# A change to a kernel

A Trainium2 kernel in Tile for eight cores. Each change is traced through the code before it is run; then its result is given, and at the end why.

## The inputs

From the reference program:

~~~python
kernel_name = 'mk_prb_d1_jaxref_r4_7d77a6'
~~~

The reference program's inputs, by name, type and shape, before any split over the cores:

~~~text
L0_attn_queries: bfloat16 [4, 1024, 256]
L0_attn_Wq: bfloat16 [256, 1024]
L0_attn_Wkv: bfloat16 [256, 2048]
L0_attn_Wout: bfloat16 [1024, 256]
L0_attn_bout: bfloat16 [256]
L0_ffn_w_gate: bfloat16 [704, 256]
L0_ffn_w_up: bfloat16 [704, 256]
L0_ffn_w_down: bfloat16 [256, 704]
~~~

## The kernel

This version passes the check below. Parts that the changes do not touch are left out, as marked.

~~~python
import numpy as np
from concourse import bass, mybir
from concourse.libnrt import (
    PhysicalAddress,
    get_dma_mask_from_physical,
    logical_to_physical_core_id,
)
from concourse.masks import make_identity
BF = mybir.dt.bfloat16
F32 = mybir.dt.float32
ALU = mybir.AluOpType
ACT = mybir.ActivationFunctionType
AX = mybir.AxisListType
ENG = mybir.EngineType
NTOK = 1024
HALF = 512
NP = 4
NKT = 8
RN22 = float(2.0**22)
SIXTH = float((1.0 + 2.0**-21) / 6.0)
GUARD_MID = float(127 << 23)
GUARD_DEV = float(96 << 23)
T0 = 16.9
ORDER = (
    117, 118, 110, 1, 6, 132, 112, 97, 4, 10, 17, 46, 125, 43, 2, 33, 12, 61, 45, 25, 26, 27, 28, 47, 135, 126,
    21, 22, 23, 24, 122, 19, 7, 9, 0, 5, 87, 3, 44, 111, 73, 15, 119, 8, 18, 14, 35, 36, 37, 38, 39, 40, 41, 42,
    29, 76, 11, 13, 98, 89, 16, 140, 141, 75, 85, 78, 50, 51, 52, 53, 31, 20, 91, 34, 48, 49, 32, 99, 65, 66, 67,
    68, 62, 60, 116, 104, 113, 54, 55, 56, 57, 64, 30, 100, 101, 102, 103, 138, 139, 114, 115, 120, 121, 133, 134,
    58, 63, 106, 107, 108, 109, 129, 80, 59, 79, 74, 130, 131, 69, 70, 71, 72, 86, 92, 123, 124, 77, 81, 82, 83,
    84, 105, 93, 94, 95, 96, 127, 128, 136, 137, 88, 90
)
DUE = (
    ((0, 1, 4, 5, 6, 7), -43.5),
    ((20, 21, 22, 25, 26, 27), -4.5),
    ((46, 47, 48), 11.5),
    ((55, 56, 57, 60, 61, 62), 1.0),
    ((63, 64, 65, 66, 67, 68, 71), -30.0),
    ((73, 74, 75, 76, 77, 78, 79, 80, 83), -0.5),
    ((98, 99, 100), -4.5),
    ((104, 105, 106, 109, 110, 111), -53.5),
    ((132, 133, 134, 135, 136, 137, 140), 56.5),
    ((143, 144, 145), -20.0),
    ((148, 149, 150), -12.5),
    ((151, 152, 153, 154, 155, 156, 157, 158, 161), 15.0),
    ((180, 181, 182, 183, 184, 185, 188), 3.5),
    ((193, 194, 195), 117.5),
    ((213, 214, 215, 216, 217, 218, 221), 74.0),
    ((224, 225, 226), -40.5),
    ((241, 242, 243, 244, 245, 246, 249), -25.0),
    ((252, 253, 254), -29.0),
    ((312,), 87.0),
)
ON = (
)
def input_shard_spec():
    return {
        "L0_attn_queries": (("core_a", "core_b"), None, None),
        "L0_ffn_w_gate": (("core_a", "core_b", "hbm"), None),
        "L0_ffn_w_up": (("core_a", "core_b", "hbm"), None),
        "L0_ffn_w_down": (("core_a", "core_b", "hbm"), None),
    }
def _rope_tables():
    inv = 1.0 / 10000.0 ** (np.arange(0, 32, 2, dtype=np.float32) / np.float32(32))
    ang = np.arange(NTOK, dtype=np.float32)[:, None] * inv[None, :].astype(np.float32)
    cos, sin = np.cos(ang).astype(np.float32), np.sin(ang).astype(np.float32)
    c = np.ones((64, NTOK), np.float32)
    s = np.zeros((64, NTOK), np.float32)
    c[0:32:2], c[1:32:2] = cos.T, cos.T
    s[0:32:2], s[1:32:2] = -sin.T, sin.T
    tab = np.stack([np.concatenate([c, c]), np.concatenate([s, s])], axis=1)
    return tab
class Op:
    def __init__(self, eng, cost, fn, deps=(), bg=None, lat=0.2, ring=None):
        self.eng, self.cost, self.fn, self.deps, self.bg, self.lat, self.ring = eng, cost, fn, list(deps), bg, lat, ring
        self.costs = eng if isinstance(eng, dict) else {"DVE": cost, "ACT": cost - 0.1} if eng == "any" else {eng: cost}
        self.end = None
        self.after = []
        self.readers = []
class Planner:
    def __init__(self, t0, rings):
        self.t = {e: t0 for e in ("PE", "DVE", "ACT", "Pool", "SP")}
        self.rings = {k: [[] for _ in range(n)] for k, n in rings.items()}
        self.fill, self.smm, self.pend = [], [], []
    def add(self, *a, **k):
        op = Op(*a, **k)
        (self.smm if op.ring == "s" else self.fill if op.eng == "PE" else self.pend).append(op)
        return op
    def ready(self, op, eng):
        t = self.t[eng]
        for d in op.deps:
            if d.end is None:
                return None
            t = max(t, d.end + (d.lat if d.eng_used != eng or eng != "PE" else 0))
        if op.ring:
            for d in self.rings[op.ring][0]:
                if d.end is None:
                    return None
                t = max(t, d.end + 0.1)
        if any(d.end is None for d in op.after):
            return None
        return t
    def emit(self, op, eng, start):
        if op.ring:
            r = self.rings[op.ring]
            r.pop(0)
            r.append(op.readers)
        op.eng_used = eng
        op.end = start + op.costs[eng]
        self.t[eng] = op.end
        op.fn(eng)
    def pick(self, eng):
        best = None
        bgs = None
        for op in self.pend:
            if eng not in op.costs:
                continue
            t = self.ready(op, eng)
            if t is None:
                continue
            if len(op.costs) > 1:
                t += 0.25 if eng == "ACT" else op.costs[eng] - min(op.costs.values())
            if op.bg is None:
                if best is None or t < best[0]:
                    best = (t, op)
            else:
                key = (max(t, self.t[eng] + 0.05), op.bg)
                if bgs is None or key < bgs[0]:
                    bgs = (key, op, t)
        if bgs and (best is None or bgs[2] + 0.5 * bgs[1].costs[eng] < best[0]):
            return bgs[2], bgs[1]
        return best
    def pick_pe(self):
        c = None
        for i, op in enumerate(self.fill[: self.window]):
            t = self.ready(op, "PE")
            if t is not None and (c is None or t + self.skip * i < c[2]):
                c = (t, op, t + self.skip * i)
        if self.smm:
            t = self.ready(self.smm[0], "PE")
            if t is not None and (c is None or t <= c[0] + self.s_bias):
                return t, self.smm[0]
        return c and c[:2]
    def keep_busy(self, t):
        a, r = self.t["PE"], self.rings["m"]
        n = int((t - a - 0.25) / 0.22)
        if n > 0 and all(d.end is not None and d.end <= a for slot in r for d in slot):
            r.pop(0)
            r.append([])
            self.idle(n)
    def run(self):
        while self.fill or self.smm or self.pend:
            c = []
            p = self.pick_pe()
            if p:
                c.append((p[0], 1, "PE", p[1]))
            for i, e in enumerate(("DVE", "ACT", "Pool", "SP")):
                p = self.pick(e)
                if p:
# ... lines 159 to 162 left out
            if self.smm and op is self.smm[0]:
                self.smm.remove(op)
                self.emit(op, eng, t + (0 if self.last_s else 0.2))
                self.last_s = True
            else:
                (self.fill if eng == "PE" else self.pend).remove(op)
                if eng == "PE":
                    self.last_s = False
                self.emit(op, eng, t)
def kernel(tc, ins, outs):
# ... lines 173 to 184 left out
    with ExitStack() as es:
        const = es.enter_context(tc.sbuf_pool(name="const", bufs=1))
        small = es.enter_context(tc.sbuf_pool(name="small", bufs=3))
        rope = es.enter_context(tc.sbuf_pool(name="rope", bufs=4))
        ptp = es.enter_context(tc.sbuf_pool(name="pt", bufs=2))
        ffn = es.enter_context(tc.sbuf_pool(name="ffn", bufs=2))
        ffn1 = es.enter_context(tc.sbuf_pool(name="ffn1", bufs=1))
        dram = es.enter_context(tc.tile_pool(name="dram", bufs=1, space=bass.MemoryType.DRAM))
        psS = es.enter_context(tc.psum_pool(name="psS", bufs=3))
        psM = es.enter_context(tc.psum_pool(name="psM", bufs=2))
        xt = const.tile([128, 8, 256], BF, name="xt")
        wq = const.tile([128, 2, 512], BF, name="wq")
        wk = const.tile([128, 2, 512], BF, name="wk")
        wv = const.tile([128, 2, 512], BF, name="wv")
        tab = const.tile([128, 2, NTOK], BF, name="tab")
        wf = const.tile([128, 3, 176], BF, name="wf")
        bo = const.tile([128, 256], BF, name="bo")
        wo = const.tile([128, 2, 4, 256], BF, name="wo")
        def load_x(eng, t, n, sel):
            eng.dma_start(
                out=xt[:, t : t + n, :],
                in_=x_in[0, bass.ds(sel * HALF + (t % 4) * 128, n * 128), :].rearrange("(t p) d -> p t d", p=128),
            )
        wcols = lambda w, o: w[:, bass.ds(hh * 512 + o, 512)].rearrange("(c p) n -> p c n", p=128)
        with tc.manual_schedule(engines={ENG.SP, ENG.Activation}):
            eps = const.tile([128, 1], F32, name="eps")
            nc.vector.memset(eps[:], 1e-5)
            zeros = const.tile([128, 512], BF, name="zeros")
            nc.vector.memset(zeros[:], 0.0)
            load_x(nc.sync, 0, 2, oth)
            load_x(nc.scalar, 2, 2, oth)
            warm = const.tile([128, 1], F32, name="warm")
            nc.scalar.activation(out=warm[:], in_=eps[:], func=ACT.Sqrt)
            nc.sync.dma_start(out=wk[:], in_=wcols(wkv_in, 0))
            nc.sync.dma_start(out=wq[:], in_=wcols(wq_in, 0))
            nc.sync.dma_start(out=tab[:, :, 0:512], in_=table[:, :, bass.ds(oth * HALF, HALF)])
            load_x(nc.sync, 4, 4, hh)
            nc.scalar.dma_start(out=wv[:], in_=wcols(wkv_in, 1024))
            nc.sync.dma_start(out=tab[:, :, 512:1024], in_=table[:, :, bass.ds(hh * HALF, HALF)])
            for i, w in enumerate((wg_in, wu_in, wd_in)):
                nc.sync.dma_start(out=wf[:, i, :], in_=w[:, :].flatten().rearrange("(p f) -> p f", p=128))
            nc.sync.dma_start(out=bo[:], in_=bo_in[None, :].broadcast_to((128, 256)))
            nc.sync.dma_start(out=wo[:, 0], in_=wo_in[bass.ds(hh * 512, 512), :].rearrange("(c p) n -> p c n", p=128))
            nc.sync.dma_start(out=wo[:, 1], in_=wo_in[bass.ds(oth * 512, 512), :].rearrange("(c p) n -> p c n", p=128))
        ident = const.tile([128, 128], BF, name="ident")
        make_identity(nc, ident[:])
        V = const.tile([128, NKT, 8, 65], BF, name="V")
        nc.gpsimd.memset(V[:, :, :, 64:65], 1.0)
        ones = const.tile([128, 1], BF, name="ones")
        nc.gpsimd.memset(ones[:], 1.0)
        fin = [const.tile([128, w], BF, name=f"fin{b}") for b, w in enumerate((512, 256, 260))]
        every = [const.tile([128, 8, w], BF, name=f"every{b}") for b, w in enumerate((512, 256))]
        last = [const.tile([64, 8, 260], BF, name=f"last{i}") for i in range(2)]
        nc.gpsimd.memset(fin[2][:, 256:260], 0.0)
        wqs = const.tile([128, 2, 128], BF, name="wqs")
        wks = const.tile([128, 2, 128], BF, name="wks")
        def swap_cols(eng, dst, src):
            a, b_ = (t.rearrange("p c (n two) -> p c n two", two=2) for t in (src, dst))
            for j in range(2):
                eng.tensor_copy(out=b_[:, :, :, j], in_=a[:, :, :, 1 - j])
        swap_cols(nc.gpsimd, wks[:], wk[:, :, 0:128])
        swap_cols(nc.gpsimd, wqs[:], wq[:, :, 0:128])
        mv = const.tile([128, 8, 2], F32, name="mv")
        rstd = const.tile([128, 8], F32, name="rstd")
        nb = const.tile([128, 8], F32, name="nb")
        xn = const.tile([128, 8, 256], BF, name="xn")
        xnT = const.tile([128, 2, NTOK], BF, name="xnT")
        def ln_stats(ts):
            sts = []
            for t in ts:
                sts.append(small.tile([128, 6], F32, name=f"st{t % 4}"))
                nc.vector.bn_stats(out=sts[-1][:], in_=xt[:, t, :])
            for t, st in zip(ts, sts):
                nc.vector.bn_aggr(out=mv[:, t, :], in_=st[:])
        def ln_rstd(b, neg):
            bs = slice(b * 4, b * 4 + 4)
            sd = small.tile([128, 4], F32, name="sd")
            nc.scalar.activation(out=sd[:], in_=mv[:, bs, 1], func=ACT.Sqrt, bias=eps[:])
            nc.vector.reciprocal(out=rstd[:, bs], in_=sd[:])
            if neg:
                nc.vector.scalar_tensor_tensor(out=nb[:, bs], in0=mv[:, bs, 0], scalar=-1.0, in1=rstd[:, bs], op0=ALU.mult, op1=ALU.mult)
        def ln_xn(t, eng):
            if eng is nc.scalar:
                nc.scalar.activation(out=xn[:, t, :], in_=xt[:, t, :], func=ACT.Identity, scale=rstd[:, t : t + 1], bias=nb[:, t : t + 1])
            else:
                eng.tensor_scalar(
                    out=xn[:, t, :], in0=xt[:, t, :], scalar1=mv[:, t, 0:1], scalar2=rstd[:, t : t + 1],
                    op0=ALU.subtract, op1=ALU.mult,
                )
        def job_xT(tp, act):
            ps = psM.tile([128, 2, 2, 128], BF, name="m", tag="m")
            for i in range(2):
                for c in range(2):
                    nc.tensor.transpose(out=ps[:, c, i, :], in_=xn[:, tp * 2 + i, c * 128 : c * 128 + 128], identity=ident[:])
            (nc.scalar.copy if act else nc.vector.tensor_copy)(
                out=xnT[:, :, tp * 256 : tp * 256 + 256], in_=ps[:].rearrange("p c i q -> p c (i q)")
            )
        pl = Planner(T0, {"m": 2, "s": 3})
        pl.window, pl.s_bias, pl.skip, pl.last_s = 57, -0.05, 0.01, False
        add = pl.add
        def idle(n):
            ps = mtile([128, 512], F32)
            for _ in range(n):
                nc.tensor.matmul(ps[:], lhsT=zeros[:, 0:128], rhs=zeros[:], start=True, stop=True)
        pl.idle = idle
        E = {"DVE": nc.vector, "ACT": nc.scalar, "Pool": nc.gpsimd, "SP": nc.sync}
        def copy(eng, out, in_):
            (nc.scalar.copy if eng == "ACT" else nc.vector.tensor_copy)(out=out, in_=in_)
        def mtile(shape, dt):
            return psM.tile(shape, dt, name="m", tag="m")
        QT = const.tile([128, NP, NTOK], BF, name="QT")
        KT = const.tile([128, NP, NTOK], BF, name="KT")
        done = {}
        def proj(ps, w, sl):
            for c in range(2):
                nc.tensor.matmul(ps, lhsT=w[:, c, :], rhs=xnT[:, c, sl], start=c == 0, stop=c == 1)
        def qk0(name, w, ws, dst, qb, deps):
            sl = slice(qb * 512, qb * 512 + 512)
            d = {}
            def mm(i, m):
                def f(_):
                    d["ps", i] = mtile([128, 512], F32)
                    proj(d["ps", i][:], m, sl)
                return f
            def t1(_):
                d["t1"] = rope.tile([128, 512], BF, name="t1")
                nc.vector.tensor_tensor(out=d["t1"][:], in0=d["ps", 0][:], in1=tab[:, 0, sl], op=ALU.mult)
            def ev(eng):
                d["t2"] = rope.tile([128, 512], BF, name="t2")
                copy(eng, d["t2"][:], d["ps", 1][:])
            def t2(_):
                nc.vector.tensor_tensor(out=d["t2"][:], in0=d["t2"][:], in1=tab[:, 1, sl], op=ALU.mult)
            def ad(_):
                nc.vector.tensor_tensor(out=dst[:, 0, sl], in0=d["t1"][:], in1=d["t2"][:], op=ALU.add)
            a = add("PE", 0.5, mm(0, w[:, :, 0:128]), deps, ring="m")
            b_ = add("PE", 0.5, mm(1, ws), deps, ring="m")
            o1 = add("DVE", 0.6, t1, [a])
            o2 = add("ACT", 0.48, ev, [b_])
            a.readers, b_.readers = [o1], [o2]
            o3 = add("DVE", 0.34, t2, [o2])
            done[name, 0, qb] = add("DVE", 0.34, ad, [o1, o3])
        def qk(name, w, dst, p, qb, due):
            sl = slice(qb * 512, qb * 512 + 512)
            d = {}
            def mm(_):
                d["ps"] = mtile([128, 512], F32)
                proj(d["ps"][:], w[:, :, p * 128 : p * 128 + 128], sl)
            def ev(eng):
                d["raw"] = rope.tile([128, 512], BF, name="raw")
                copy(eng, d["raw"][:], d["ps"][:])
            def sw(_):
                d["sw"] = rope.tile([128, 512], BF, name="sw")
                r2, s2 = (t[:].rearrange("(n two) f -> n two f", two=2) for t in (d["raw"], d["sw"]))
                for j in range(2):
                    nc.sync.dma_start(out=s2[:, j, :], in_=r2[:, 1 - j, :])
            def t1(eng):
                E[eng].tensor_tensor(out=dst[:, p, sl], in0=d["raw"][:], in1=tab[:, 0, sl], op=ALU.mult)
            def t2(eng):
                E[eng].tensor_tensor(out=d["sw"][:], in0=d["sw"][:], in1=tab[:, 1, sl], op=ALU.mult)
            def ad(eng):
                E[eng].tensor_tensor(out=dst[:, p, sl], in0=dst[:, p, sl], in1=d["sw"][:], op=ALU.add)
            a = add("PE", 0.5, mm, [xTop[2 * qb], xTop[2 * qb + 1]], ring="m")
            e = add("any", 0.58, ev, [a] + ringdep("rope"))
            a.readers = [e]
            dm = add("SP", 0.8, sw, [e], lat=2.3)
            o1 = add({"DVE": 0.34, "Pool": 1.11}, 0, t1, [e], bg=due)
            o2 = add({"DVE": 0.34, "Pool": 1.11}, 0, t2, [dm], bg=due)
            o3 = add({"DVE": 0.34, "Pool": 1.11}, 0, ad, [o1, o2], bg=due)
            used("rope", [o3])
            done[name, p, qb] = o3
        rings = {"rope": [[]] * 4}
        def ringdep(k):
            return list(rings[k][0])
        def used(k, ops):
            rings[k] = rings[k][1:] + [ops]
        def v(kt):
            d = {}
            def mm(_):
                d["ps"] = mtile([128, 512], F32)
                for c in range(2):
                    nc.tensor.matmul(d["ps"][:], lhsT=xnT[:, c, kt * 128 : kt * 128 + 128], rhs=wv[:, c, :], start=c == 0, stop=c == 1)
            def ev(eng):
                copy(eng, V[:, kt, :, 0:64], d["ps"][:].rearrange("p (h d) -> p h d", d=64))
            a = add("PE", 0.5, mm, [xTop[kt // 2]], ring="m")
            a.readers = [add("any", 0.58, ev, [a])]
            done["V", kt] = a.readers[0]
        def xT(tp):
            d = {}
            def mm(_):
                d["ps"] = mtile([128, 2, 2, 128], BF)
                for i in range(2):
                    for c in range(2):
                        nc.tensor.transpose(out=d["ps"][:, c, i, :], in_=xn[:, tp * 2 + i, c * 128 : c * 128 + 128], identity=ident[:])
            def ev(eng):
                copy(eng, xnT[:, :, tp * 256 : tp * 256 + 256], d["ps"][:].rearrange("p c i q -> p c (i q)"))
            a = add("PE", 0.3, mm, [xnop[tp * 2], xnop[tp * 2 + 1]], ring="m")
            xTop[tp] = add("any", 0.4, ev, [a])
            a.readers = [xTop[tp]]
        def quant(src, dst, n, deps, due):
            nb_ = n // 16
            P = 128
# ... lines 386 to 388 left out
            def f1(_):
                d["am"] = small.tile([P, nb_], F32, name="q_am")
                nc.vector.tensor_reduce(out=d["am"][:], in_=blk(src()), axis=AX.X, op=ALU.max, apply_absolute_value=True)
            def f2(_):
                d["sc"] = small.tile([P, nb_], F32, name="q_sc")
                nc.vector.tensor_scalar(out=d["sc"][:], in0=d["am"][:], scalar1=SIXTH, scalar2=1e-12, op0=ALU.mult, op1=ALU.max)
            def f3(_):
                d["rs"] = small.tile([P, nb_], F32, name="q_rs")
                nc.vector.reciprocal(out=d["rs"][:], in_=d["sc"][:])
            def f4(eng):
                d["v"] = ffn.tile([P, n], F32, name="q_v")
                E[eng].tensor_tensor(out=blk(d["v"][:]), in0=blk(src()), in1=rsb(d["rs"]), op=ALU.mult)
            def f5(eng):
                d["c"] = ffn.tile([P, n], F32, name="q_c")
                if eng == "ACT":
                    nc.scalar.activation(out=d["c"][:], in_=d["v"][:], func=ACT.Abs)
                    return
                nc.vector.tensor_scalar(
                    out=d["c"][:].bitcast(mybir.dt.int32), in0=d["v"][:].bitcast(mybir.dt.int32), scalar1=0x7FFFFFFF,
                    scalar2=None, op0=ALU.bitwise_and,
                )
            def f6(_):
                nc.vector.tensor_scalar(out=d["c"][:], in0=d["c"][:], scalar1=1.0, scalar2=RN22, op0=ALU.max, op1=ALU.mult)
            def f7(_):
                nc.gpsimd.tensor_tensor(out=d["v"][:], in0=d["v"][:], in1=d["c"][:], op=ALU.add)
            def f8(_):
                nc.gpsimd.tensor_tensor(out=d["v"][:], in0=d["v"][:], in1=d["c"][:], op=ALU.subtract)
            def f9(eng):
                E[eng].tensor_tensor(out=blk(dst()), in0=blk(d["v"][:]), in1=rsb(d["sc"]), op=ALU.mult)
# ... lines 418 to 420 left out
            o = add("DVE", 0.05 + 0.43 * m, f3, [o], bg=due)
            dp = {"DVE": 0.05 + 1.08 * m, "Pool": 2.4 * m}
            o = add(dp, 0, f4, [o] + ringdep("q"), bg=due)
            o = add({"DVE": 0.05 + 0.57 * m, "ACT": 0.2 + 0.72 * m}, 0, f5, [o], bg=due)
            o = add("DVE", 0.05 + 0.57 * m, f6, [o], bg=due)
            o = add("Pool", 2.4 * m, f7, [o])
            o = add("Pool", 2.4 * m, f8, [o])
            o = add(dp, 0, f9, [o], bg=due)
            used("q", [o])
            return o
        rings["q"] = [[]] * 2
        wqd = const.tile([128, 528], BF, name="wqd")
        wdr = dram.tile([3, 22528], BF, name="wdr")
        wrow = const.tile([88, 2, 256], BF, name="wrow")
        wdrow = const.tile([32, 768], BF, name="wdrow")
        nc.gpsimd.memset(wdrow[:, 704:768], 0.0)
        wmine = const.tile([128, 544], BF, name="wmine")
        wall = const.tile([128, 8, 544], BF, name="wall")
        def ffn_weights(deps, due):
            o = quant(lambda: wf[:].rearrange("p a b -> p (a b)"), lambda: wqd[:], 528, deps, due)
            d = {}
            def bounce(_):
                nc.sync.dma_start(out=wdr[:, :].rearrange("a (p f) -> p a f", p=128), in_=wqd[:].rearrange("p (a f) -> p a f", a=3))
                nc.sync.dma_start(out=wrow[:], in_=wdr[0:2, :].rearrange("a (p f) -> p a f", p=88))
                nc.sync.dma_start(out=wdrow[:, 0:704], in_=wdr[2, :].rearrange("(p f) -> p f", p=32))
            def mm(_):
                ps = d["ps"] = mtile([128, 1024], BF)
                for i in range(2):
                    for c in range(2):
                        o_ = (i * 2 + c) * 88
                        nc.tensor.transpose(out=ps[:, o_ : o_ + 88], in_=wrow[:, i, c * 128 : c * 128 + 128], identity=ident[0:88, 0:88])
                for c in range(6):
                    o_ = 352 + c * 32
                    nc.tensor.transpose(out=ps[:, o_ : o_ + 32], in_=wdrow[:, c * 128 : c * 128 + 128], identity=ident[0:32, 0:32])
            def ev(eng):
                copy(eng, wmine[:], d["ps"][:, 0:544])
            def send(_):
                with tc.collective(replica_groups=groups, shared_outs=[wall[:]], sems=1) as cc:
                    (recv,) = cc.sems
                    inc = cc.remote_dma_broadcast_einops(wall[:], wmine[:], remote_sem=recv, repeat="R p f -> S p R f")
                    cc.wait_inc(recv, inc, acquire=[wall[:]])
            o = add("SP", 0.3, bounce, [o], lat=5.5)
            done["wrow"] = o
            def finish():
                a = add("PE", 0.5, mm, [done["wrow"]], ring="m")
                e = add("any", 0.5, ev, [a])
                a.readers = [e]
                done["wall"] = add("Pool", 0.3, send, [e], lat=5.0)
            return finish
        blocks = [(p, o, n) for o, n in ((0, 512), (512, 256), (768, 128), (896, 128)) for p in range(NP)]
        OTX = const.tile([128, NP * 512 + 32], BF, name="OTX")
        ORX = const.tile([128, NP * 512 + 32], BF, name="ORX")
        split = lambda t: t[:, 0 : NP * 512].rearrange("p (a q) -> p a q", a=NP)
        RC = [const.tile([128, 32], F32, name=f"RC{q}") for q in range(2)]
        nc.gpsimd.memset(RC[1][:], 1.0)
        OT = [split(OTX), const.tile([128, NP, 512], BF, name="OT1")]
        OR = split(ORX)
# ... lines 478 to 483 left out
        def pt(i):
            j, u0 = PT[i]
            return pt_tile[j][:, u0:8]
        def scores(i):
# ... lines 488 to 490 left out
            for u in range(NKT // per):
                d = {}
                def mm(_, u=u, d=d):
                    s = d["s"] = psS.tile([128, 2, 512], F32, name="s")
                    for j in range(per):
                        kt = u * per + j
                        for h in range(2):
                            r = slice(h * 64, h * 64 + 64)
                            nc.tensor.matmul(
                                s[:, h, j * nq : j * nq + nq], lhsT=KT[r, p, kt * 128 : kt * 128 + 128], rhs=QT[r, p, q0 : q0 + nq],
                                start=True, stop=True, tile_position=(h * 64, 0),
                            )
                def ex(_, u=u, d=d):
                    if PT[i][0] not in pt_tile:
                        pt_tile[PT[i][0]] = ptp.tile([128, NKT, 2, 512], BF, name="PT")
                    nc.scalar.activation(out=pt(i)[:, u], in_=d["s"][:], func=ACT.Exp, scale=0.125)
                deps = [done["K", p, (u * per) // 4], done["Q", p, q0 // 512]]
                a = add("PE", 0.28, mm, deps, ring="s")
                old = [o for b in pt_blocks.get(PT[i][0] - 2, []) for o in pvop[b]] if u == 0 and PT[i][1] == 0 else []
                e = add("ACT", 0.905, ex, [a] + old)
                a.readers = [e]
                e.after = exps["all"][-1:]
                exps["all"].append(e)
                exps[i, u] = e
        def pv_mm(ps, i, h, qt, kt, start, stop):
            p, q0, nq = blocks[i]
            per = 512 // nq
            o = (kt % per) * nq + qt * 128
            nc.tensor.matmul(ps, lhsT=pt(i)[:, kt // per, h, o : o + 128], rhs=V[:, kt, 2 * p + h, :], start=start, stop=stop)
        def pv(i):
            blk = blocks[i]
            p, q0, nq = blk
            n = nq // 128
            qb, o = q0 // 512, (q0 % 512) // 128
            pvop[i] = []
            nops = []
            banks = [[0], [1]] if n == 4 else [[0, 1]]
            ng = min(4, 2 * n)
            for heads in banks:
                nh = len(heads)
                d = {}
                groups_ = [(h, qt) for h in heads for qt in range(n)]
                def mm(_, g=0, d=d, groups_=groups_, heads=heads, nh=nh):
                    if g == 0:
                        d["ps"] = mtile([128, nh, n, 65], F32)
                    h, qt = groups_[g]
                    for kt in range(NKT):
                        pv_mm(d["ps"][:, h - heads[0], qt, :], i, h, qt, kt, kt == 0, kt == NKT - 1)
                def nrm(_, d=d, heads=heads, nh=nh):
                    ps = d["ps"]
                    if blk not in On:
                        On[blk] = small.tile([128, 4, 128], BF, name="On")
                    rec = RC[qb][:].rearrange("p (a h t) -> p a h t", a=NP, h=2)[:, p, heads[0] : heads[0] + nh, o : o + n]
                    nc.vector.reciprocal(out=rec, in_=ps[:, :, :, 64])
                    nc.vector.tensor_tensor(
                        out=On[blk][:, 0:n, heads[0] * 64 : heads[0] * 64 + nh * 64].rearrange("p t (h d) -> p h t d", h=nh),
                        in0=ps[:, :, :, 0:64], in1=rec.unsqueeze(3).broadcast_to((128, nh, n, 64)), op=ALU.mult,
                    )
                first = None
                for g in range(ng):
                    f = lambda e_, g=g, mm=mm: mm(e_, g)
                    deps = ([exps[i, u] for u in range(8 * nq // 512)] + [done["V", kt] for kt in range(NKT)]) if g == 0 else [last]
                    last = add("PE", 0.3, f, deps, ring="m" if g == 0 else None)
                    first = first or last
                    pvop[i].append(last)
                nop = add("DVE", 0.37 + 0.045 * ng, nrm, [last])
                first.readers = [nop]
                nops.append(nop)
            d2 = {}
            def tr(_):
                d2["ps"] = mtile([128, 512], BF)
                for qt in range(n):
                    nc.tensor.transpose(out=d2["ps"][:, qt * 128 : qt * 128 + 128], in_=On[blk][:, qt, :], identity=ident[:])
            def ev(eng):
                copy(eng, OT[qb][:, p, q0 % 512 : q0 % 512 + nq], d2["ps"][:, 0:nq])
            def finish():
                a = add("PE", 0.07 * n, tr, nops, ring="m")
                e = add("any", 0.1 + 0.07 * n, ev, [a])
                a.readers = [e]
                done["OT", i] = e
            return finish
        def exchange():
            def cp(_):
                nc.vector.tensor_copy(out=OTX[:, NP * 512 :], in_=RC[0][:])
            def send(_):
                with tc.collective(replica_groups=groups, shared_outs=[ORX[:]], sems=2) as cc:
                    recv, passed = cc.sems
                    met = cc.remote_sem_update_broadcast(passed).ins
                    for arm in tc.SwitchCoreId([ENG.Pool], n=512):
                        rank = arm.logical % 8
                        lp = arm.logical - rank + (rank ^ 1)
                        pd = logical_to_physical_core_id(lp, arm.node_id_4, trn_type="TRN2")
                        mask = get_dma_mask_from_physical(arm.pa.phys, pd)
                        pa = PhysicalAddress.from_phys(pd)
                        cc.remote_dma_fused([
                            bass.RemoteDMATransfer(
                                dma_engine_mask=mask, srcs=[OTX[:]],
                                dsts=[bass.Dst(ORX[:], rid=pa.rid, pnc=pa.pnc, write_sem=recv.sem)],
                                alu_op=bass.HOSTGEN_ALU_COPY,
                            )
                        ])
                    cc.wait_inc(recv, 16, acquire=[ORX[:]])
                    cc.wait_inc(passed, met.remote_sem_inc(), acquire=[ORX[:]])
            o = add("DVE", 0.1, cp, [done["OT", 3]])
            done["OR"] = add("Pool", 0.3, send, [o], lat=5.0)
        xq = const.tile([128, 4, 256], BF, name="xq")
        xqT = const.tile([128, 2, 512], BF, name="xqT")
        acc = const.tile([128, 4, 256], F32, name="acc")
        hq = [const.tile([128, 768], BF, name=f"hq{t}") for t in range(2)]
        for t in range(2):
            nc.gpsimd.memset(hq[t][:, 704:768], 0.0)
        hT = const.tile([128, 2, 6, 128], BF, name="hT")
        def xquant(tp, due):
            d = {}
            def f(i):
                def g(eng):
                    if i == 0:
                        d["x"] = ffn.tile([128, 2, 256], F32, name="xnf")
                    t = 4 + tp * 2 + i
                    if eng == "ACT":
                        nc.scalar.activation(out=d["x"][:, i, :], in_=xt[:, t, :], func=ACT.Identity, scale=rstd[:, t : t + 1], bias=nb[:, t : t + 1])
                        return
                    nc.vector.tensor_scalar(
                        out=d["x"][:, i, :], in0=xt[:, t, :], scalar1=mv[:, t, 0:1], scalar2=rstd[:, t : t + 1],
                        op0=ALU.subtract, op1=ALU.mult,
                    )
                return g
            def ac(i):
                def g(_):
                    t = tp * 2 + i
                    nc.gpsimd.tensor_tensor(out=acc[:, t, :], in0=xt[:, 4 + t, :], in1=bo[:], op=ALU.add)
                return g
            a0 = add("DVE", 0.33, f(0), [done["K", 0, 1]], bg=due)
            a1 = add("DVE", 0.33, f(1), [a0], bg=due)
            o = quant(lambda: d["x"][:].rearrange("p t d -> p (t d)"),
                      lambda: xq[:, tp * 2 : tp * 2 + 2, :].rearrange("p t d -> p (t d)"), 512, [a1], due)
            for i in range(2):
                done["acc0", tp * 2 + i] = add("Pool", 0.63, ac(i), [o])
            d2 = {}
            def mm(_):
                d2["ps"] = mtile([128, 2, 2, 128], BF)
                for i in range(2):
                    for c in range(2):
                        nc.tensor.transpose(out=d2["ps"][:, c, i, :], in_=xq[:, tp * 2 + i, c * 128 : c * 128 + 128], identity=ident[:])
            def ev(eng):
                copy(eng, xqT[:, :, tp * 256 : tp * 256 + 256], d2["ps"][:].rearrange("p c i q -> p c (i q)"))
            def finish():
                a = add("PE", 0.3, mm, [o], ring="m")
                a.readers = [add("any", 0.4, ev, [a])]
                done["xqT", tp] = a.readers[0]
            return finish
        hf = {}
        def gu(t, j):
            d = {}
            def mm(name, off):
                def f(_):
                    ps = d[name] = mtile([128, 352], F32)
                    for c in range(2):
                        nc.tensor.matmul(
                            ps[:], lhsT=xqT[:, c, t * 128 : t * 128 + 128],
                            rhs=wall[:, j * 4 : j * 4 + 4, off + c * 88 : off + c * 88 + 88], start=c == 0, stop=c == 1,
                        )
                return f
            def th(_):
                d["th"] = ffn.tile([128, 352], F32, name="th")
                nc.scalar.activation(out=d["th"][:], in_=d["g"][:], func=ACT.Tanh, scale=0.5)
            def ha(_):
                d["ha"] = ffn.tile([128, 352], F32, name="ha")
                nc.vector.scalar_tensor_tensor(out=d["ha"][:], in0=d["th"][:], scalar=1.0, in1=d["g"][:], op0=ALU.add, op1=ALU.mult)
            def hm(_):
                if t not in hf:
                    hf[t] = ffn.tile([128, 704], F32, name="hf")
                nc.vector.scalar_tensor_tensor(
                    out=hf[t][:, j * 352 : j * 352 + 352], in0=d["ha"][:], scalar=0.5, in1=d["u"][:], op0=ALU.mult, op1=ALU.mult
                )
            a = add("PE", 0.34, mm("g", 0), [done["wall"], done["xqT", t // 2]], ring="m")
            b_ = add("PE", 0.34, mm("u", 176), [a], ring="m")
            o1 = add("ACT", 0.36, th, [a])
            o2 = add("DVE", 0.44, ha, [o1])
            o3 = add("DVE", 0.44, hm, [o2, b_] + ringdep("hf"))
            a.readers, b_.readers = [o2], [o3]
            done["hf", t, j] = o3
        rings["hf"] = [[]] * 2
        def hquant(t, due):
            done["hq", t] = quant(lambda: hf[t][:], lambda: hq[t % 2][:, 0:704], 704,
                                  [done["hf", t, 0], done["hf", t, 1]] + ([done["hT", t - 2]] if t >= 2 else []), due)
            used("hf", [done["hq", t]])
        def htr(t):
            d = {}
            def mm(_):
                d["ps"] = mtile([128, 6, 128], BF)
                for c in range(6):
                    nc.tensor.transpose(out=d["ps"][:, c, :], in_=hq[t % 2][:, c * 128 : c * 128 + 128], identity=ident[:])
            def ev(eng):
                copy(eng, hT[:, t % 2], d["ps"][:])
            a = add("PE", 0.45, mm, [done["hq", t]] + ([done["down", t - 2]] if t >= 2 else []), ring="m")
            a.readers = [add("any", 0.55, ev, [a])]
            done["hT", t] = a.readers[0]
        def down(t):
            d = {}
            def mm(_):
                ps = d["ps"] = mtile([128, 256], F32)
                for c in range(6):
                    nc.tensor.matmul(ps[:], lhsT=hT[:, t % 2, c, :], rhs=wall[:, :, 352 + c * 32 : 384 + c * 32], start=c == 0, stop=c == 5)
            def ad(_):
                nc.vector.tensor_tensor(out=acc[:, t, :], in0=d["ps"][:], in1=acc[:, t, :], op=ALU.add)
            a = add("PE", 0.8, mm, [done["hT", t]], ring="m")
            a.readers = [add("DVE", 0.34, ad, [a, done["acc0", t]])]
            done["down", t] = a.readers[0]
        osrc = [(1, OR, p) for p in range(NP)] + [(0, OT[1], p) for p in range(NP)]
        def out_mm(ps, t, ks):
            for k in ks:
                o, src, p = osrc[k]
                nc.tensor.matmul(ps, lhsT=src[:, p, t * 128 : t * 128 + 128], rhs=wo[:, o, p, :], start=k == 0, stop=k == 7)
        def outp(t):
            d = {}
            def mm(_):
                d["ps"] = mtile([128, 256], F32)
                out_mm(d["ps"][:], t, range(8))
            def ad(_):
                nc.vector.tensor_tensor(out=fin[max(t - 1, 0)][:, t % 2 * 256 * (t < 2) : t % 2 * 256 * (t < 2) + 256], in0=d["ps"][:], in1=acc[:, t, :], op=ALU.add)
            a = add("PE", 1.1, mm, [done["OR"], done["down", t]] + [done["OT", i] for i in (range(4, 8) if t < 2 else range(8, 12))], ring="m")
            a.readers = [add("DVE", 0.34, ad, [a])]
            done["fin", t] = a.readers[0]
        def gather(b):
            with tc.collective(replica_groups=groups, shared_outs=[every[b][:]], sems=1) as cc:
                (recv,) = cc.sems
                inc = cc.remote_dma_broadcast_einops(every[b][:], fin[b][:], remote_sem=recv, repeat="R p f -> S p R f")
                cc.wait_inc(recv, inc, acquire=[every[b][:]])
        def gather_last():
            with tc.collective(replica_groups=groups, shared_outs=[t[:] for t in last], sems=2) as cc:
                inc = [
                    cc.remote_dma_broadcast_einops(t[:], fin[2][i * 64 : i * 64 + 64, :], remote_sem=cc.sems[i], repeat="R p f -> S p R f")
                    for i, t in enumerate(last)
                ]
                for i, t in enumerate(last):
                    cc.wait_inc(cc.sems[i], inc[i], acquire=[t[:]])
        o_view = out[:, :, :].rearrange("b (h t p) d -> p t (b h) d", h=2, p=128)
        def store0():
            for r in range(8):
                nc.sync.dma_start(out=o_view[:, 0:2, r], in_=every[0][:, r, :].rearrange("p (t d) -> p t d", d=256))
        def store1():
            nc.sync.dma_start(out=o_view[:, 2, 0], in_=fin[1][:])
            nc.sync.dma_start(out=o_view[:, 2, 1:8], in_=every[1][:, 1:8, :])
        def store2():
            nc.sync.dma_start(out=o_view[:, 3, 0], in_=fin[2][:, 0:256])
            for i, eng in enumerate((nc.sync, nc.scalar)):
                eng.dma_start(out=o_view[i * 64 : i * 64 + 64, 3, 1:8], in_=last[i][:, 1:8, 0:256])
        def last_tile():
            d = {}
            def pvm(kts):
                def f(_):
                    if kts[0] == 0:
                        d["pv"] = mtile([128, 2, 65], F32)
                    for kt in kts:
                        for h in range(2):
                            nc.tensor.matmul(
                                d["pv"][:, h, :], lhsT=pt(15)[:, kt // 4, h, kt % 4 * 128 : kt % 4 * 128 + 128], rhs=V[:, kt, 6 + h, :],
                                start=kt == 0 and h == 0, stop=kt == NKT - 1, skip_group_check=True,
                            )
                return f
            def nrm(_):
                d["on"] = small.tile([128, 4, 128], BF, name="On")
                nc.vector.reciprocal(out=last_rec, in_=d["pv"][:, :, 64])
                nc.vector.tensor_tensor(
                    out=d["on"][:, 0, :].rearrange("p (h d) -> p h d", h=2), in0=d["pv"][:, :, 0:64],
                    in1=last_rec.unsqueeze(2).broadcast_to((128, 2, 64)), op=ALU.mult,
                )
            def tr(_):
                d["tr"] = mtile([128, 128], BF)
                nc.tensor.transpose(out=d["tr"][:], in_=d["on"][:, 0, :], identity=ident[:])
            def ev(_):
                nc.vector.tensor_copy(out=OT[1][:, NP - 1, 384:512], in_=d["tr"][:])
            def om(ks):
                def f(_):
                    if ks[0] == 0:
                        d["po"] = psS.tile([128, 2, 512], F32, name="s")
                    out_mm(d["po"][:, 0, 0:256], 3, ks)
                return f
            def ad(_):
                nc.vector.tensor_tensor(out=fin[2][:, 0:256], in0=d["po"][:, 0, 0:256], in1=acc[:, 3, :], op=ALU.add)
            c = add("PE", 0.9, om(range(6)), [done["OR"], done["OT", 12], done["OT", 13], pl.smm[-1]], ring="s")
            pl.smm.remove(c)
            pl.fill.append(c)
            c6 = add("PE", 0.15, om([6]), [c, done["OT", 14]])
            a = add("PE", 0.3, pvm(range(4)), [exps[15, 0]] + [done["V", kt] for kt in range(NKT)], ring="m")
            b = add("PE", 0.3, pvm(range(4, 8)), [a, exps[15, 1]])
# ... lines 778 to 781 left out
            t.readers = [e]
            g = add("DVE", 0.4, lambda _: guard_most(), [done["OR"], done["OT", 14]], bg=99)
            n.after = [g]
            add("DVE", 0.1, lambda _: guard_last(), [e])
            c7 = add("PE", 0.15, om([7]), [c6, e])
            c.readers = [add("DVE", 0.34, ad, [c7, done["down", 3]])]
            pl.goal = c.readers[0]
        dev = const.tile([128, 2, 32], F32, name="dev")
        last_rec = RC[1][:].rearrange("p (a h t) -> p a h t", a=NP, h=2)[:, NP - 1, :, 3]
        def guard_most():
            nc.vector.tensor_scalar(
                out=dev[:, 0, :], in0=ORX[:, NP * 512 :].bitcast(mybir.dt.int16), scalar1=GUARD_MID / 65536, scalar2=65536.0,
                op0=ALU.subtract, op1=ALU.mult,
            )
            nc.vector.tensor_scalar(
                out=dev[:, 1, :], in0=RC[1][:].bitcast(mybir.dt.int32), scalar1=GUARD_MID, scalar2=None, op0=ALU.subtract,
            )
            nc.vector.tensor_reduce(out=fin[2][:, 258:259], in_=dev[:].rearrange("p a b -> p (a b)"), axis=AX.X, op=ALU.max, apply_absolute_value=True)
        def guard_last():
            nc.vector.tensor_scalar(
                out=fin[2][:, 256:258], in0=last_rec.bitcast(mybir.dt.int32), scalar1=GUARD_MID, scalar2=None, op0=ALU.subtract,
            )
        def dummy():
            ps = psS.tile([128, 2, 512], F32, name="s")
            nc.tensor.matmul(ps[:, 0, :], lhsT=zeros[:, 0:128], rhs=zeros[:], start=True, stop=True)
        with tc.manual_schedule(engines={ENG.PE, ENG.DVE, ENG.Activation, ENG.SP}):
# ... lines 808 to 813 left out
            for i in range(12):
                dummy()
            job_xT(0, False)
            job_xT(1, False)
            xTop, xnop = {}, {}
            for tp in range(2):
# ... lines 820 to 822 left out
            def sq(_):
                nonlocal_sd["sd"] = small.tile([128, 4], F32, name="sd")
                nc.scalar.activation(out=nonlocal_sd["sd"][:], in_=mv[:, 4:8, 1], func=ACT.Sqrt, bias=eps[:])
                nc.scalar.activation(out=warm[:], in_=eps[:], func=ACT.Exp)
# ... lines 827 to 829 left out
            def rc(_):
                nc.vector.reciprocal(out=rstd[:, 4:8], in_=nonlocal_sd["sd"][:])
                nc.vector.scalar_tensor_tensor(out=nb[:, 4:8], in0=mv[:, 4:8, 0], scalar=-1.0, in1=rstd[:, 4:8], op0=ALU.mult, op1=ALU.mult)
# ... lines 833 to 908 left out
            outp(1)
            g0 = add("Pool", 0.3, lambda _: gather(0), [done["fin", 0], done["fin", 1]], lat=6)
            add("SP", 0.3, lambda _: store0(), [g0])
            down(3)
# ... lines 913 to 924 left out
            outp(2)
            g1 = add("Pool", 0.3, lambda _: gather(1), [done["fin", 2]], lat=4)
            add("SP", 0.3, lambda _: store1(), [g1])
            scores(13)
# ... lines 929 to 936 left out
            last_tile()
            pl.fill = [pl.fill[i] for i in ORDER]
            for steps, due in DUE:
                for i in steps:
                    pl.pend[i].bg = due
            for i, eng in ON:
                pl.pend[i].costs = {eng: pl.pend[i].costs[eng]}
            pl.run()
            gather_last()
            store2()
        bad = const.tile([64, 2], F32, name="bad")
        for i, t in enumerate(last):
            nc.vector.tensor_reduce(out=bad[:, i : i + 1], in_=t[:, :, 256:260], axis=AX.XY, op=ALU.max, apply_absolute_value=True)
        bad16 = const.tile([64, 2], BF, name="bad16")
        nc.vector.tensor_scalar(out=bad16[:], in0=bad[:], scalar1=GUARD_DEV, scalar2=None, op0=ALU.is_gt)
        psb = psM.tile([1, 1], F32, name="m", tag="m")
        for i in range(2):
            nc.tensor.matmul(psb[:], lhsT=bad16[:, i : i + 1], rhs=ones[0:64, :], start=i == 0, stop=i == 1)
        cnt = const.tile([1, 1], mybir.dt.int32, name="cnt")
        nc.vector.tensor_copy(out=cnt[:], in_=psb[:])
        unsafe = nc.values_load(cnt[0:1, 0:1], min_val=0, max_val=1024)
        def slow_pair(p):
# ... lines 959 to 964 left out
            for i, dst, halves in ((0, QT, (1,)), (1, KT, (0, 1))):
                ws = (wqs, wks)[i]
                swap_cols(nc.vector, ws[:], w3[i])
                for hf_ in halves:
                    sl = slice(hf_ * 512, hf_ * 512 + 512)
                    tt = []
                    for k, w in enumerate((w3[i], ws)):
                        ps = psM.tile([128, 512], F32, name="m", tag="m")
                        proj(ps[:], w, sl)
                        tt.append(rope.tile([128, 512], BF, name=f"t{k + 1}"))
                        nc.vector.tensor_tensor(out=tt[k][:], in0=ps[:], in1=tab[:, k, sl], op=ALU.mult)
                    nc.vector.tensor_tensor(out=dst[:, 0, sl], in0=tt[0][:], in1=tt[1][:], op=ALU.add)
            for g in range(2):
                ps = psM.tile([128, 4, 128], F32, name="m", tag="m")
# ... lines 979 to 985 left out
            for t in range(4):
                on = small.tile([128, 4, 128], BF, name="On")[:, 0, :]
                for h in range(2):
                    r = slice(h * 64, h * 64 + 64)
                    s = psS.tile([128, 2, 512], F32, name="s")
# ... lines 991 to 995 left out
                    mx = small.tile([128, 1], F32, name="mx")
                    nc.vector.tensor_reduce(out=mx[:], in_=s[:].rearrange("p a b -> p (a b)"), axis=AX.X, op=ALU.max)
                    nc.vector.tensor_scalar(out=mx[:], in0=mx[:], scalar1=-0.125, scalar2=None, op0=ALU.mult)
                    pt = ptp.tile([128, NKT, 2, 512], BF, name="PT")
                    pr = pt[:, 0, :, :].rearrange("p a b -> p (a b)")
                    nc.scalar.activation(out=pr, in_=s[:].rearrange("p a b -> p (a b)"), func=ACT.Exp, scale=0.125, bias=mx[:])
                    ps = psM.tile([128, 1024], BF, name="m", tag="m")
# ... lines 1003 to 1006 left out
                    pv = psM.tile([128, 65], F32, name="m", tag="m")
                    for kt in range(NKT):
                        nc.tensor.matmul(pv[:], lhsT=pq[:, kt * 128 : kt * 128 + 128], rhs=V[:, kt, h, :], start=kt == 0, stop=kt == NKT - 1)
                    rc = small.tile([128, 1], F32, name="rc")
                    nc.vector.reciprocal(out=rc[:], in_=pv[:, 64:65])
                    nc.vector.tensor_scalar(out=on[:, r], in0=pv[:, 0:64], scalar1=rc[:], scalar2=None, op0=ALU.mult)
                ps = psM.tile([128, 128], BF, name="m", tag="m")
                nc.tensor.transpose(out=ps[:], in_=on, identity=ident[:])
                ot = OT[1][:, 0, t * 128 : t * 128 + 128]
                nc.vector.tensor_copy(out=ot, in_=ps[:])
                pf = psM.tile([128, 256], F32, name="m", tag="m")
                nc.tensor.matmul(pf[:], lhsT=ot, rhs=wo3, start=True, stop=True)
                nc.vector.tensor_tensor(out=acc[:, t, :], in0=pf[:], in1=acc[:, t, :], op=ALU.add)
        with tc.If(unsafe > 0):
            with tc.For_i(0, 2 * NP, 1) as p:
                slow_pair(p)
            for b, (t, n) in enumerate(((0, 2), (2, 1), (3, 1))):
# ... lines 1024 to 1031 left out
~~~

## The check

Each version is built for the chip and then run in the instruction-level simulator with its race detector on. The run must end, and the outputs must be finite and agree with the reference within bounds. A version can fail by a data race, a semaphore race, a deadlock, NaN or inf, wrong values, a read of memory that it has not written, or a refusal by the build. The simulator fills memory that was never written with NaN and refuses most reads of bytes that still belong to an earlier tile. Tile gives a tile its slot at its first write; tiles of one tag take their slots in the order in which the code first writes them, while other ready work may be reordered; a deadlock over slots is found when the kernel is built. The race detector takes semaphore waits and drains, with what follows from them, as order. Queue order serves between TensorE's matmuls and transposes, except in the row-tile case below; on another engine it does not order a compute instruction's write after an earlier compute instruction's read, whatever the distance. It also counts as data races, when nothing orders them, two engines on one PSUM bank and 32-partition quadrant, reads included; two matmuls from different row tiles of one tiling mode into one bank and quadrant; and two Pool instructions in which different Q7 cores both read or both write the same 16 partitions, the cores being counted from each operand's start partition. A wait on an engine's compute instruction covers its earlier compute instructions. Most reads of SBUF or PSUM bytes last written under another tensor's name are refused, padding included.

## Change 1, to the kernel above

~~~diff
--- before.py
+++ after.py
@@ -22,35 +22,44 @@
 GUARD_DEV = float(96 << 23)
 T0 = 16.9
 ORDER = (
-    117, 118, 110, 1, 6, 132, 112, 97, 4, 10, 17, 46, 125, 43, 2, 33, 12, 61, 45, 25, 26, 27, 28, 47, 135, 126,
-    21, 22, 23, 24, 122, 19, 7, 9, 0, 5, 87, 3, 44, 111, 73, 15, 119, 8, 18, 14, 35, 36, 37, 38, 39, 40, 41, 42,
-    29, 76, 11, 13, 98, 89, 16, 140, 141, 75, 85, 78, 50, 51, 52, 53, 31, 20, 91, 34, 48, 49, 32, 99, 65, 66, 67,
-    68, 62, 60, 116, 104, 113, 54, 55, 56, 57, 64, 30, 100, 101, 102, 103, 138, 139, 114, 115, 120, 121, 133, 134,
-    58, 63, 106, 107, 108, 109, 129, 80, 59, 79, 74, 130, 131, 69, 70, 71, 72, 86, 92, 123, 124, 77, 81, 82, 83,
-    84, 105, 93, 94, 95, 96, 127, 128, 136, 137, 88, 90
+    62, 61, 106, 107, 108, 109, 1, 111, 9, 119, 91, 117, 118, 25, 26, 27, 28, 129, 4, 125, 6, 5, 113, 110, 97, 21,
+    22, 23, 24, 10, 73, 2, 17, 8, 76, 78, 19, 75, 12, 7, 3, 0, 46, 11, 65, 66, 67, 68, 99, 43, 104, 33, 135, 15,
+    63, 14, 16, 112, 132, 45, 85, 29, 87, 32, 13, 18, 116, 122, 89, 133, 134, 31, 44, 20, 50, 51, 52, 53, 64, 48,
+    49, 35, 36, 37, 38, 47, 60, 79, 123, 124, 140, 141, 39, 40, 41, 42, 80, 34, 100, 101, 102, 103, 98, 54, 55,
+    56, 57, 58, 59, 74, 130, 131, 77, 105, 69, 70, 71, 72, 92, 120, 121, 81, 82, 83, 84, 127, 128, 30, 114, 115,
+    126, 93, 94, 95, 96, 86, 90, 88, 136, 137, 138, 139
 )
 DUE = (
-    ((0, 1, 4, 5, 6, 7), -43.5),
-    ((20, 21, 22, 25, 26, 27), -4.5),
-    ((46, 47, 48), 11.5),
-    ((55, 56, 57, 60, 61, 62), 1.0),
-    ((63, 64, 65, 66, 67, 68, 71), -30.0),
-    ((73, 74, 75, 76, 77, 78, 79, 80, 83), -0.5),
-    ((98, 99, 100), -4.5),
-    ((104, 105, 106, 109, 110, 111), -53.5),
-    ((132, 133, 134, 135, 136, 137, 140), 56.5),
-    ((143, 144, 145), -20.0),
-    ((148, 149, 150), -12.5),
-    ((151, 152, 153, 154, 155, 156, 157, 158, 161), 15.0),
-    ((180, 181, 182, 183, 184, 185, 188), 3.5),
-    ((193, 194, 195), 117.5),
-    ((213, 214, 215, 216, 217, 218, 221), 74.0),
-    ((224, 225, 226), -40.5),
-    ((241, 242, 243, 244, 245, 246, 249), -25.0),
-    ((252, 253, 254), -29.0),
-    ((312,), 87.0),
+    ((0, 1, 4, 5, 6, 7), -29.0),
+    ((20, 21, 22, 25, 26, 27), 23.0),
+    ((46, 47, 48), -9.5),
+    ((55, 56, 57, 60, 61, 62), 19.0),
+    ((63, 64, 65, 66, 67, 68, 71), -92.5),
+    ((73, 74, 75, 76, 77, 78, 79, 80, 83), 10.0),
+    ((98, 99, 100), -14.0),
+    ((104, 105, 106, 109, 110, 111), -67.5),
+    ((132, 133, 134, 135, 136, 137, 140), 36.5),
+    ((143, 144, 145), -31.5),
+    ((148, 149, 150), -57.0),
+    ((151, 152, 153, 154, 155, 156, 157, 158, 161), 29.5),
+    ((180, 181, 182, 183, 184, 185, 188), 47.0),
+    ((193, 194, 195), 107.0),
+    ((213, 214, 215, 216, 217, 218, 221), 82.5),
+    ((224, 225, 226), 30.5),
+    ((241, 242, 243, 244, 245, 246, 249), 39.0),
+    ((252, 253, 254), -39.5),
+    ((312,), 115.5),
 )
 ON = (
+    (7, "ACT"), (17, "DVE"), (18, "ACT"), (20, "Pool"), (22, "Pool"), (23, "ACT"), (25, "DVE"), (26, "Pool"), (40,
+    "DVE"), (41, "DVE"), (42, "DVE"), (44, "DVE"), (46, "Pool"), (51, "ACT"), (52, "ACT"), (53, "DVE"), (61,
+    "DVE"), (62, "Pool"), (66, "DVE"), (67, "DVE"), (78, "Pool"), (79, "DVE"), (98, "Pool"), (99, "DVE"), (100,
+    "DVE"), (101, "ACT"), (102, "DVE"), (104, "DVE"), (109, "DVE"), (111, "Pool"), (114, "ACT"), (135, "DVE"),
+    (136, "DVE"), (141, "DVE"), (143, "DVE"), (144, "Pool"), (145, "DVE"), (148, "Pool"), (149, "DVE"), (150,
+    "DVE"), (156, "DVE"), (157, "DVE"), (161, "DVE"), (183, "Pool"), (184, "DVE"), (190, "DVE"), (194, "DVE"),
+    (195, "Pool"), (221, "Pool"), (224, "DVE"), (226, "DVE"), (233, "ACT"), (245, "DVE"), (249, "Pool"), (250,
+    "DVE"), (252, "DVE"), (253, "DVE"), (260, "DVE"), (268, "ACT"), (273, "ACT"), (282, "DVE"), (290, "ACT"),
+    (301, "DVE"), (305, "ACT"), (309, "ACT")
 )
 def input_shard_spec():
     return {
@@ -280,7 +289,7 @@
                 out=xnT[:, :, tp * 256 : tp * 256 + 256], in_=ps[:].rearrange("p c i q -> p c (i q)")
             )
         pl = Planner(T0, {"m": 2, "s": 3})
-        pl.window, pl.s_bias, pl.skip, pl.last_s = 57, -0.05, 0.01, False
+        pl.window, pl.s_bias, pl.skip, pl.last_s = 53, -0.05, 0.01, False
         add = pl.add
         def idle(n):
             ps = mtile([128, 512], F32)
~~~

### Trace

1. The diff, hunk by hunk.
   - `ORDER`: a new order for the PE list `pl.fill`. It alters the sequence of `psM` tag "m" tiles and of the transposes that read `On`.
   - `DUE`: new `bg` numbers on the same index groups.
   - `ON`: formerly empty, now 65 pairs that pin a pending op to one engine.
   - `pl.window` 57 becomes 53.
   - No tile shape, pool size, semaphore or operand is edited.

2. Is `ORDER` still a permutation? The rows hold 26, 28, 26, 25, 25 and 12 entries, 142 in all. Ranges 0 to 20, 21 to 28, 29 to 34, 35 to 42, 43 to 49, 50 to 57, 58 to 64, 65 to 72, 73 to 80, 81 to 84, 85 to 92, 93 to 99, 100 to 105, 106 to 113 and 114 to 141 each appear whole and once. No PE op is lost or repeated.

3. Do the `ON` keys exist? `pl.pend[i].costs[eng]` raises if not. The `DUE` groups show quant layouts: 63 to 68 with 71 gives f4=66, f5=67, pinned to DVE, and both have that key. 78 Pool and 79 DVE are f4 and f5. 156, 157 and 161 are f4, f5 and f9, all DVE. 183 Pool, 184 DVE, 221 Pool, 245 DVE and 249 Pool fit. Rope triples such as 98, 143 and 148 admit DVE or Pool; 23 ACT, 44, 53, 102, 141 and 250 sit two before a triple, where `e` is "any". Indices 282, 290, 301 and 305 fall on "any" copies counted back from `g` at 312. Some indices rest on lines left out.

4. Are the pinned operands legal? Pool receives `t1`, `t2`, `ad`, f4 and f9, whose inputs are all SBUF. PSUM evacuations are pinned only to ACT or DVE. The Trainium skill's PSUM page bars GpSimd from PSUM, and none of the decoded pins breaks that. Operands start at partition 0, so the Q7 cores keep their own 16 partitions.

5. Can f1 to f3 run too far ahead? `q_am`, `q_sc` and `q_rs` have three slots. `ffn_weights` and two `xquant` make three. `hquant(0)` needs the wall and xqT 0, so the first two quants are over. `hquant(2)` needs `hf` with `ringdep("hf")`, hence hq 0. At most three are live. `q_v` is covered too: its f4 carries `ringdep("q")`.

6. Can `raw` and `PT` overrun? `ev` depends on `o3` four blocks earlier, so four chains hold at most four `raw` tiles. `ex` carries `old`, the PV ops two tiles back, for two `PT` slots. Both are guarded in the planner whatever the order.

7. Does `On` carry a guard? `nrm` does `On[blk] = small.tile([128, 4, 128], BF, name="On")` with `bufs=3`. It is added as `add("DVE", 0.37 + 0.045 * ng, nrm, [last])`, with no `ringdep`. The slot is released only by `tr`, a PE op of `finish`. So nothing in the planner keeps `nrm` of block 3 behind `tr` of block 0; only the PE order does.

8. Where is `tr` of block 0? PV groups of n=4 blocks take eight fill entries: 21 to 28, 35 to 42, 50 to 57, 65 to 72. Entries 29 to 34 lie between blocks 0 and 1. The pending indices there read: a rope op at 96 to 100, a lone "any" at 101 (pinned to ACT), rope ops at 102 and 107. A lone "any" with one PE op fits a transpose and its copy, and lines up with fill entry 30. The calls in 833 to 908 are left out, so this is an inference, not a quoted fact.

9. When may entry 30 be issued? `pick_pe` scans `self.fill[: self.window]`. Formerly 30 stood at position 92 with window 57, so 36 earlier entries had to go first. Now it stands at position 127 with window 53: 127-52=75 entries must go first.

10. How many entries are issued by the first `nrm` of block 3? Two xT, six qk0, nine further K and Q ops for half 0 and eight V come to 25. PV of blocks 0 to 2 adds 24, and four groups of block 3 make 53. Entries below 69 that may also have gone are the gate/up pairs, the quant transposes, the wall transposes, some Q ops for half 1 and two `tr`. All of 0 to 68 but entry 30 is only 68. Reaching 75 would need several entries from later in the list, some of which wait for the wall exchange and late quants. So the new position probably puts `nrm` of block 3 ahead of `tr` of block 0.

11. What would follow? The fourth `On` tile waits for a `tr` if blocks 0, 1 and 2 all still hold their slots. Block 3's `mtile` is freed only by that `nrm`. "m" has two slots, so a later allocation on the PE waits for `nrm` if the other slot stays held. With `engines={ENG.PE, ENG.DVE, ...}` in `manual_schedule`, the planner's order is kept: DVE waits on PE's `tr`, PE waits on DVE's `nrm`. That would then be a slot cycle, found at the build.

12. Do other transposes run the same risk? Entry 47 enters after 33 are issued and 62 at once, before the blocks that would reuse their slots. Entry 86 enters after 83, near its own place. These look bearable.

13. Could reordering change accumulation in PSUM? PV groups stay chained by `deps=[last]`, `c6` follows `c`, `b` follows `a`. Each "m" tile is one bank and `psS` takes 3 x 2 banks, 8 in all. Tile still makes the waits, so race and value faults find no foothold.

14. Weighing. Permutation, engine keys, rings and PSUM hold. The one unguarded resource is `On` with three slots, and the likely transpose of block 0 has been moved from a gate of 36 issued entries to 75. The identity of entry 30 and the exact interleaving rest on unseen lines, so doubt remains; the forecast is a slot deadlock at the build.

Verdict before the run: it deadlocks (chance of passing: 45 in 100).

### Result

The version read memory that it had not written, or went out of bounds.

~~~text
concourse.bass_interp.WorkerFailure: Worker process crashed during simulation: 5 (exit code 1), 8 (exit code 1)
Worker 5 raised RuntimeError: Attempt to read data for sbuf tensor OTX_195 (id: 41) accessed memory that's partially uninitialized
(The other workers' errors are in this exception's `raised`, and on stderr.)
~~~

## Why change 1 failed

Another version passed the same check. Against the failing version (the hunks that bear on the fault; 2 others are left out):

~~~diff
--- before.py
+++ after.py
@@ -600,7 +600,7 @@
                         ])
                     cc.wait_inc(recv, 16, acquire=[ORX[:]])
                     cc.wait_inc(passed, met.remote_sem_inc(), acquire=[ORX[:]])
-            o = add("DVE", 0.1, cp, [done["OT", 3]])
+            o = add("DVE", 0.1, cp, [done["OT", i] for i in range(NP)])
             done["OR"] = add("Pool", 0.3, send, [o], lat=5.0)
         xq = const.tile([128, 4, 256], BF, name="xq")
         xqT = const.tile([128, 2, 512], BF, name="xqT")
~~~

The message names `OTX`. `OT = [split(OTX), ...]` makes it the first 4 x 512 columns, one 512-column slab per block 0 to 3, filled by each block's `ev`; `cp` fills the last 32. The only printed reader is the exchange, `srcs=[OTX[:]]`, which takes all 2080 columns.

Its gate is `add("DVE", 0.1, cp, [done["OT", 3]])`, and `send` depends on `cp`. Nothing printed ties blocks 0 to 2 to it: `outp` waits for `done["OR"]` and for blocks 4 and up. The planner may therefore emit `send` once block 3's copy is out, while another block's transpose still sits in `pl.fill`. Tile takes dependencies from the traced order, so that later copy becomes a write after the read. The slab is then unwritten when sent. Which slab is missing is not named, and the printed lines do not settle it.

The starting kernel has the same line; only its emission order protected it. The repair's `[done["OT", i] for i in range(NP)]` makes the send wait for all four copies: a cure, whatever the order. A chip would be harmed, by the code: the peer's `ORX` receives stale bytes that `outp` multiplies, and `guard_most` examines only the 32 reciprocal columns. Not run.

The trace in hindsight. No step visited `exchange`. Step 7 asked whether the planner alone keeps `On` in order, then stopped at that tile; the same question put to `OTX` meets `[done["OT", 3]]` beside `srcs=[OTX[:]]`. In a change that permutes `ORDER`, one dependency for four writers shows the hazard before any run.

Steps 8 to 11 reached a slot cycle by inferring that entry 30 is block 0's transpose and judging that 75 entries could not go first. The positions 92 and 127, counted from zero, and the gates 36 and 75 are right, but the build produced a program that ran, so the cycle did not exist. Step 12 called the moved transposes "bearable" after testing them only against slot reuse, not against who reads their copies.

Step 13 is false: "Tile still makes the waits, so race and value faults find no foothold". Tile orders a read after a write only if the write was traced first. Step 14's "The one unguarded resource is `On` with three slots" is false for the same reason: the slabs of `OTX` were unguarded too.

To carry over. When a change reorders a planner's list, compare for each op the buffers its function reads with its `deps`, above all a send that reads a whole tile filled by several ops: where those ops are not chained by their own `deps`, a dependency on the last writer alone holds only while the order stays.
